# Start of the kernel: loading of the token weights and the first patch tile, the waits of the first projection, and PE filler counts in the expert phase

A Trainium2 kernel in raw Bass, reviewed for correctness before it was run.

## The reference

~~~python
import numpy as np
import jax
import jax.numpy as jnp
def _softmax(x, axis=-1):
    return jax.nn.softmax(x, axis=axis)
def _gelu(x):
    return jax.nn.gelu(x, approximate=True)
def _silu(x):
    return jax.nn.silu(x)
def _sigmoid(x):
    return jax.nn.sigmoid(x)
def _layernorm(x, axis=-1, eps=1e-05):
    m = jnp.mean(x, axis=axis, keepdims=True)
    v = jnp.var(x, axis=axis, keepdims=True)
    return (x - m) / jnp.sqrt(v + eps)
def _scatter_add(tgt, idx, src, axis=0):
    return tgt.at[idx].add(src)
def _segment_sum(src, seg, n):
    return jax.ops.segment_sum(src, seg, n)
kernel_name = 'mk_vit_tower_d1_tok_img768_r4_a71a41'
def setup_inputs(seed: int=0):
    np.random.seed(seed)
    _w = jnp.asarray
    def _rec_inputs():
        import jax
        import jax.numpy as jnp
        _rk = jax.random.key(seed)
        x = -0.00016672 + 0.999947 * jax.random.normal(jax.random.fold_in(_rk, 1), (32, 3, 96, 96), jnp.float32)
        return x
    x = _rec_inputs()
    def _L0_tok_setup():
        import jax, jax.numpy as jnp
        import numpy as np
        PH = PW = 16
        key = jax.random.key(seed)
        k1, k2, k3 = jax.random.split(key, 3)
        B, C, H, W_ = (64, 3, 96, 96)
        embed_dim = 192
        patch_dim = C * PH * PW
        x = jax.random.normal(k1, (B, C, H, W_), dtype=jnp.float32)
        W = jax.random.normal(k2, (embed_dim, patch_dim), dtype=jnp.float32) * 0.02
        b = jax.random.normal(k3, (embed_dim,), dtype=jnp.float32) * 0.02
        return {'x': x, 'W': W, 'b': b}
    _L0_tok_all = _L0_tok_setup()
    _L0_tok_in = {k: v for k, v in _L0_tok_all.items() if k in ('W', 'b')}
    del _L0_tok_all
    def _L0_attn_setup():
        import jax, jax.numpy as jnp
        import numpy as np
        EPS = 1e-05
        B, T, C = (8, 512, 192)
        H = 4 * C
        LAYER_ID, N_LAYER = (4, 12)
        def _ln(x, w, b):
            mu = x.mean(-1, keepdims=True)
            var = ((x - mu) ** 2).mean(-1, keepdims=True)
            return (x - mu) / jnp.sqrt(var + EPS) * w + b
        def _wkv_scan(w, k, v):
            a0 = jnp.zeros(k.shape[1:], k.dtype)
            b0 = jnp.zeros_like(a0)
            m0 = jnp.full_like(a0, -1e+38)
            def step(carry, kv):
                a, b, m = carry
                kt, vt = kv
                mm = jnp.maximum(m + w, kt)
                e1 = jnp.exp(m + w - mm)
                e2 = jnp.exp(kt - mm)
                return ((e1 * a + e2 * vt, e1 * b + e2, mm), (a, b, m))
            _, (A, Bd, M) = jax.lax.scan(step, (a0, b0, m0), (k, v))
            return (A, Bd, M)
        def bi_wkv(w, u, k, v):
            kt = jnp.swapaxes(k, 0, 1)
            vt = jnp.swapaxes(v, 0, 1)
            af, bf, mf = _wkv_scan(w, kt, vt)
            ab, bb, mb = _wkv_scan(w, kt[::-1], vt[::-1])
            ab, bb, mb = (ab[::-1], bb[::-1], mb[::-1])
            kk = kt + u
            M = jnp.maximum(jnp.maximum(mf, mb), kk)
            ef = jnp.exp(mf - M)
            eb = jnp.exp(mb - M)
            ec = jnp.exp(kk - M)
            y = (ef * af + eb * ab + ec * vt) / (ef * bf + eb * bb + ec)
            return jnp.swapaxes(y, 0, 1)
        key = jax.random.key(seed)
        ks = jax.random.split(key, 9)
        x = jax.random.normal(ks[0], (B, T, C), jnp.float32)
        r01 = LAYER_ID / (N_LAYER - 1)
        h = np.arange(C, dtype=np.float64)
        decay = (-5.0 + 8.0 * (h / (C - 1)) ** (0.7 + 1.3 * r01)).astype(np.float32)
        zigzag = ((np.arange(C) + 1) % 3 - 1).astype(np.float32) * 0.5
        first = (np.float32(np.log(0.3)) + zigzag).astype(np.float32)
        s = 0.02
        return {'x': x, 'ln1_w': jnp.ones((C,), jnp.float32), 'ln1_b': jnp.zeros((C,), jnp.float32), 'ln2_w': jnp.ones((C,), jnp.float32), 'ln2_b': jnp.zeros((C,), jnp.float32), 'decay': jnp.asarray(decay), 'first': jnp.asarray(first), 'Wk_a': s * jax.random.normal(ks[1], (C, C), jnp.float32), 'Wv_a': s * jax.random.normal(ks[2], (C, C), jnp.float32), 'Wr_a': s * jax.random.normal(ks[3], (C, C), jnp.float32), 'Wo_a': s * jax.random.normal(ks[4], (C, C), jnp.float32), 'Wk_f': s * jax.random.normal(ks[5], (H, C), jnp.float32), 'Wv_f': s * jax.random.normal(ks[6], (C, H), jnp.float32), 'Wr_f': s * jax.random.normal(ks[7], (C, C), jnp.float32)}
    _L0_attn_all = _L0_attn_setup()
    _L0_attn_in = {k: v for k, v in _L0_attn_all.items() if k in ('ln1_w', 'ln1_b', 'ln2_w', 'ln2_b', 'decay', 'first', 'Wk_a', 'Wv_a', 'Wr_a', 'Wo_a', 'Wk_f', 'Wv_f', 'Wr_f')}
    del _L0_attn_all
    def _L0_ffn_setup():
        import jax, jax.numpy as jnp
        import numpy as np
        B, N, D, H, E, HID, TOPK = (8, 197, 192, 12, 8, 768, 2)
        def _layernorm(x, w, b, eps=1e-05):
            mu = jnp.mean(x, axis=-1, keepdims=True)
            var = jnp.mean((x - mu) ** 2, axis=-1, keepdims=True)
            return (x - mu) * jax.lax.rsqrt(var + eps) * w + b
        key = jax.random.key(seed)
        ks = jax.random.split(key, 8)
        s = 0.02
        return {'x': jax.random.normal(ks[0], (B, N, D), jnp.float32), 'norm1_w': jnp.ones((D,), jnp.float32), 'norm1_b': jnp.zeros((D,), jnp.float32), 'qkv_w': jax.random.normal(ks[1], (3 * D, D), jnp.float32) * s, 'qkv_b': jnp.zeros((3 * D,), jnp.float32), 'proj_w': jax.random.normal(ks[2], (D, D), jnp.float32) * s, 'proj_b': jnp.zeros((D,), jnp.float32), 'norm2_w': jnp.ones((D,), jnp.float32), 'norm2_b': jnp.zeros((D,), jnp.float32), 'w_gate': jax.random.normal(ks[3], (D, E), jnp.float32) * s, 'W1': jax.random.normal(ks[4], (E, D, HID), jnp.float32) * s, 'b1': jnp.zeros((E, HID), jnp.float32), 'W2': jax.random.normal(ks[5], (E, HID, D), jnp.float32) * s, 'b2': jnp.zeros((E, D), jnp.float32)}
    _L0_ffn_all = _L0_ffn_setup()
    _L0_ffn_in = {k: v for k, v in _L0_ffn_all.items() if k in ('norm1_w', 'norm1_b', 'qkv_w', 'qkv_b', 'proj_w', 'proj_b', 'norm2_w', 'norm2_b', 'w_gate', 'W1', 'b1', 'W2', 'b2')}
    del _L0_ffn_all
    return {'x': x, 'L0_tok_W': _L0_tok_in['W'], 'L0_tok_b': _L0_tok_in['b'], 'L0_attn_ln1_w': _L0_attn_in['ln1_w'], 'L0_attn_ln1_b': _L0_attn_in['ln1_b'], 'L0_attn_ln2_w': _L0_attn_in['ln2_w'], 'L0_attn_ln2_b': _L0_attn_in['ln2_b'], 'L0_attn_decay': _L0_attn_in['decay'], 'L0_attn_first': _L0_attn_in['first'], 'L0_attn_Wk_a': _L0_attn_in['Wk_a'], 'L0_attn_Wv_a': _L0_attn_in['Wv_a'], 'L0_attn_Wr_a': _L0_attn_in['Wr_a'], 'L0_attn_Wo_a': _L0_attn_in['Wo_a'], 'L0_attn_Wk_f': _L0_attn_in['Wk_f'], 'L0_attn_Wv_f': _L0_attn_in['Wv_f'], 'L0_attn_Wr_f': _L0_attn_in['Wr_f'], 'L0_ffn_norm1_w': _L0_ffn_in['norm1_w'], 'L0_ffn_norm1_b': _L0_ffn_in['norm1_b'], 'L0_ffn_qkv_w': _L0_ffn_in['qkv_w'], 'L0_ffn_qkv_b': _L0_ffn_in['qkv_b'], 'L0_ffn_proj_w': _L0_ffn_in['proj_w'], 'L0_ffn_proj_b': _L0_ffn_in['proj_b'], 'L0_ffn_norm2_w': _L0_ffn_in['norm2_w'], 'L0_ffn_norm2_b': _L0_ffn_in['norm2_b'], 'L0_ffn_w_gate': _L0_ffn_in['w_gate'], 'L0_ffn_W1': _L0_ffn_in['W1'], 'L0_ffn_b1': _L0_ffn_in['b1'], 'L0_ffn_W2': _L0_ffn_in['W2'], 'L0_ffn_b2': _L0_ffn_in['b2']}
def reference(x, L0_tok_W, L0_tok_b, L0_attn_ln1_w, L0_attn_ln1_b, L0_attn_ln2_w, L0_attn_ln2_b, L0_attn_decay, L0_attn_first, L0_attn_Wk_a, L0_attn_Wv_a, L0_attn_Wr_a, L0_attn_Wo_a, L0_attn_Wk_f, L0_attn_Wv_f, L0_attn_Wr_f, L0_ffn_norm1_w, L0_ffn_norm1_b, L0_ffn_qkv_w, L0_ffn_qkv_b, L0_ffn_proj_w, L0_ffn_proj_b, L0_ffn_norm2_w, L0_ffn_norm2_b, L0_ffn_w_gate, L0_ffn_W1, L0_ffn_b1, L0_ffn_W2, L0_ffn_b2):
    import jax
    import jax.numpy as jnp
    def _L0_tok_ref(x, W, b):
        import jax, jax.numpy as jnp
        import numpy as np
        PH = PW = 16
        B, C, H, Wd = x.shape
        Hp, Wp = (H // PH, Wd // PW)
        patches = x.reshape(B, C, Hp, PH, Wp, PW)
        patches = patches.transpose(0, 2, 4, 1, 3, 5).reshape(B, Hp * Wp, C * PH * PW)
        return jnp.einsum('bnp,ep->bne', patches, W) + b
    def _L0_attn_ref(x, ln1_w, ln1_b, ln2_w, ln2_b, decay, first, Wk_a, Wv_a, Wr_a, Wo_a, Wk_f, Wv_f, Wr_f):
        import jax, jax.numpy as jnp
        import numpy as np
        EPS = 1e-05
        B, T, C = (8, 512, 192)
        H = 4 * C
        LAYER_ID, N_LAYER = (4, 12)
        def _ln(x, w, b):
            mu = x.mean(-1, keepdims=True)
            var = ((x - mu) ** 2).mean(-1, keepdims=True)
            return (x - mu) / jnp.sqrt(var + EPS) * w + b
        def _wkv_scan(w, k, v):
            a0 = jnp.zeros(k.shape[1:], k.dtype)
            b0 = jnp.zeros_like(a0)
            m0 = jnp.full_like(a0, -1e+38)
            def step(carry, kv):
                a, b, m = carry
                kt, vt = kv
                mm = jnp.maximum(m + w, kt)
                e1 = jnp.exp(m + w - mm)
                e2 = jnp.exp(kt - mm)
                return ((e1 * a + e2 * vt, e1 * b + e2, mm), (a, b, m))
            _, (A, Bd, M) = jax.lax.scan(step, (a0, b0, m0), (k, v))
            return (A, Bd, M)
        def bi_wkv(w, u, k, v):
            kt = jnp.swapaxes(k, 0, 1)
            vt = jnp.swapaxes(v, 0, 1)
            af, bf, mf = _wkv_scan(w, kt, vt)
            ab, bb, mb = _wkv_scan(w, kt[::-1], vt[::-1])
            ab, bb, mb = (ab[::-1], bb[::-1], mb[::-1])
            kk = kt + u
            M = jnp.maximum(jnp.maximum(mf, mb), kk)
            ef = jnp.exp(mf - M)
            eb = jnp.exp(mb - M)
            ec = jnp.exp(kk - M)
            y = (ef * af + eb * ab + ec * vt) / (ef * bf + eb * bb + ec)
            return jnp.swapaxes(y, 0, 1)
        Bn, Tn, Cn = x.shape
        h = _ln(x, ln1_w, ln1_b)
        k = h @ Wk_a.T
        v = h @ Wv_a.T
        sr = jax.nn.sigmoid(h @ Wr_a.T)
        y = bi_wkv(decay / Tn, first / Tn, k, v)
        x = x + sr * y @ Wo_a.T
        h = _ln(x, ln2_w, ln2_b)
        kf = jnp.square(jax.nn.relu(h @ Wk_f.T))
        x = x + jax.nn.sigmoid(h @ Wr_f.T) * (kf @ Wv_f.T)
        return x
    def _L0_ffn_ref(x, norm1_w, norm1_b, qkv_w, qkv_b, proj_w, proj_b, norm2_w, norm2_b, w_gate, W1, b1, W2, b2):
        import jax, jax.numpy as jnp
        import numpy as np
        B, N, D, H, E, HID, TOPK = (8, 197, 192, 12, 8, 768, 2)
        def _layernorm(x, w, b, eps=1e-05):
            mu = jnp.mean(x, axis=-1, keepdims=True)
            var = jnp.mean((x - mu) ** 2, axis=-1, keepdims=True)
            return (x - mu) * jax.lax.rsqrt(var + eps) * w + b
        Bx, Nx, C = x.shape
        hd = C // H
        scale = hd ** (-0.5)
        xn = _layernorm(x, norm1_w, norm1_b)
        qkv = (xn @ qkv_w.T + qkv_b).reshape(Bx, Nx, 3, H, hd).transpose(2, 0, 3, 1, 4)
        q, k, v = (qkv[0], qkv[1], qkv[2])
        attn = jax.nn.softmax(jnp.einsum('bhqd,bhkd->bhqk', q, k) * scale, axis=-1)
        o = jnp.einsum('bhqk,bhkd->bqhd', attn, v).reshape(Bx, Nx, C)
        x = x + (o @ proj_w.T + proj_b)
        xn2 = _layernorm(x, norm2_w, norm2_b).reshape(-1, C)
        T = xn2.shape[0]
        logits = xn2 @ w_gate
        top_vals, top_idx = jax.lax.top_k(logits, TOPK)
        gates = jax.nn.softmax(top_vals, axis=-1)
        gates_full = jnp.zeros((T, E), xn2.dtype).at[jnp.arange(T)[:, None], top_idx].add(gates)
        def body(acc, p):
            w1, bb1, w2, bb2, g = p
            h = jax.nn.gelu(xn2 @ w1 + bb1, approximate=False)
            return (acc + g[:, None] * (h @ w2 + bb2), None)
        moe_out, _ = jax.lax.scan(body, jnp.zeros_like(xn2), (W1, b1, W2, b2, gates_full.T))
        return x + moe_out.reshape(Bx, Nx, C)
    h = _L0_tok_ref(x, L0_tok_W, L0_tok_b)
    h = h + _L0_attn_ref(_layernorm(h, axis=-1), L0_attn_ln1_w, L0_attn_ln1_b, L0_attn_ln2_w, L0_attn_ln2_b, L0_attn_decay, L0_attn_first, L0_attn_Wk_a, L0_attn_Wv_a, L0_attn_Wr_a, L0_attn_Wo_a, L0_attn_Wk_f, L0_attn_Wv_f, L0_attn_Wr_f)
    h = h + _L0_ffn_ref(_layernorm(h, axis=-1), L0_ffn_norm1_w, L0_ffn_norm1_b, L0_ffn_qkv_w, L0_ffn_qkv_b, L0_ffn_proj_w, L0_ffn_proj_b, L0_ffn_norm2_w, L0_ffn_norm2_b, L0_ffn_w_gate, L0_ffn_W1, L0_ffn_b1, L0_ffn_W2, L0_ffn_b2)
    return h
_drawn_inputs = setup_inputs
def setup_inputs(seed=0):
    import zlib
    import numpy as np
    out = dict(_drawn_inputs(seed))
    spreads = {'L0_attn_ln1_w': (1.0, 0.6),
     'L0_attn_ln1_b': (0.0, 0.8),
     'L0_attn_ln2_w': (1.0, 0.6),
     'L0_attn_ln2_b': (0.0, 0.8),
     'L0_ffn_norm1_w': (1.0, 0.6),
     'L0_ffn_norm1_b': (0.0, 0.8),
     'L0_ffn_qkv_b': (0.0, 0.631),
     'L0_ffn_proj_b': (0.0, 0.581),
     'L0_ffn_norm2_w': (1.0, 0.6),
     'L0_ffn_norm2_b': (0.0, 2.0),
     'L0_ffn_b1': (0.0, 2.0),
     'L0_ffn_b2': (0.0, 0.815)}
    factors = {'L0_attn_decay': 8.0,
     'L0_attn_first': 31.191,
     'L0_attn_Wk_a': 8.0,
     'L0_attn_Wv_a': 8.0,
     'L0_attn_Wr_a': 8.0,
     'L0_attn_Wo_a': 8.0,
     'L0_attn_Wk_f': 3.219,
     'L0_attn_Wv_f': 2.953,
     'L0_attn_Wr_f': 8.0,
     'L0_ffn_qkv_w': 7.914,
     'L0_ffn_proj_w': 3.899,
     'L0_ffn_W1': 3.608}
    for name, (base, spread) in spreads.items():
        noise = np.random.default_rng([zlib.crc32(name.encode()), seed]).standard_normal(out[name].shape)
        drawn = base * np.exp(spread * noise) if base else spread * noise
        out[name] = jnp.asarray(drawn.astype(out[name].dtype))
    for name, factor in factors.items():
        out[name] = (out[name] * factor).astype(out[name].dtype)
    return out
~~~

## The kernel before

This version passed the check below.

Parts that the change does not touch are left out, as marked.

~~~python
from contextlib import ExitStack
import concourse.bass as bass
from concourse import mybir
F32 = mybir.dt.float32
I32 = mybir.dt.int32
U32 = mybir.dt.uint32
ALU = mybir.AluOpType
ACT = mybir.ActivationFunctionType
AX = mybir.AxisListType
B, NT, C = 32, 36, 192
TOK = B * NT
PD = 768
KP = PD // 128
G = 4
GI = B // G
GT = GI * NT
T = 128
TILES = TOK // T
C1 = C - 128
HID = 768
HB = HID // 128
NH, HD = 12, 16
HS = 3
NS = NH // HS
HW = HD + 1
SW = HS * HW
NR = C // 32
E = 8
MT = (2 * TOK + E * 127) // 128
FULL = 2 * TOK // 128
XW = 256 + E
EPS = 1e-5
FAR = -1e38
SPLIT = (0, 2, 4, 6, TILES)
BATCH = {"a": (0, 3, 5, 7, TILES), "2": SPLIT, "b": SPLIT, "g": SPLIT}
BT = 3
# ... lines 37 to 44 left out
def cuts(t, n):
    marks = sorted({T * t, T * t + T} | {x for x in range(0, TOK, n) if T * t < x < T * t + T})
    out = []
    for lo, hi in zip(marks, marks[1:]):
        a, b = lo - T * t, hi - T * t
        if a == 32 and b > 64:
            out += [(lo // n, 32, 64), (lo // n, 64, b)]
        else:
            out.append((lo // n, a, b))
    return out
WHOLE = 1.5 * 2.0 ** 30
WHOLE64 = 1.5 * 2.0 ** 29
CI = 16
IC = CI + CI // 2
PITCH = NT + 1
WL = IC * PITCH + 1
WS = WL + 1
WN = IC * NT
CONST = [("ident", 128), ("iota", 128), ("before", T), ("ones", T), ("head0", 8), ("head1", 4),
         ("slab", C), ("slot", MT + 1), ("token", TILES), ("spare", 1), ("keep", E * TILES),
         ("tile", TILES), ("power", 6)]
CHAN = ["ln1_w", "ln1_b", "ln2_w", "ln2_b", "n1_w", "n1_b", "n2_w", "n2_b", "decay", "first",
        "q_b", "k_b", "v_b"]
def offsets(parts):
    at, out = 0, {}
    for name, n in parts:
        out[name] = (at, n)
        at += n
    return out, at
CAT, CN = offsets(CONST)
VAT = {name: 2 * i for i, name in enumerate(CHAN)}
ORDER = """
tok:0 tok:1 tok:2 stats:a:0 apply:a:0 tok:3 tok:4 tok:5 turn:a:0 kvr:0:0 stats:a:1 apply:a:1 turn:a:1 kvr:0:1 wkv:0:0
wkv:0:1 kvr:1:0 wkv:0:2 kvr:1:1 sub:0:0 wexp:0:0 sub:0:1 sub:0:2 wexp:0:1 sub:0:3 wexp:0:2 wexp:0:3 wexp:0:4 wkv:0:3
kvr:2:1 tok:6 wkv:0:4 wkv:0:5 tok:7 tok:8 kvr:2:0 wexp:0:5 stats:a:2 stats:a:3 apply:a:2 apply:a:3 turn:a:2 turn:a:3
wkv:0:6 rc:0 wkv:0:7 kvr:0:2 kvr:0:3 wkv:1:0 wkv:1:1 kvr:2:2 wo:0 hx:0 wo:1 kvr:1:3 hx:1 sub:1:0 sub:1:1 wexp:1:0
wexp:1:1 wkv:1:2 stats:2:0 kvr:1:2 sub:1:2 wkv:1:3 wexp:1:2 sub:1:3 wexp:1:3 wexp:1:4 apply:2:0 turn:2:0 kvr:2:3
wexp:1:5 wkv:1:4 wkv:1:5 stats:2:1 kf:0:0 apply:2:1 kf:1:0 kf:2:0 wkv:1:6 rc:1 wkv:1:7 rv:0 rv:1 turn:2:1 wo:2 hx:2 ff:0 wo:3
hx:3 stats:2:2 stats:2:3 apply:2:2 apply:2:3 kf:0:1 kf:1:1 kf:2:1 turn:2:2 turn:2:3 stats:b:0 apply:b:0 turn:b:0 rv:2 rv:3
ff:1 kf:0:2 kf:1:2 kf:2:2 vt:0 stats:b:1 apply:b:1 turn:b:1 rv:4 qk:0 rv:5 spread:0:0 spread:1:0 kf:0:3 kf:1:3 kf:2:3 ff:2 stats:b:2
apply:b:2 turn:b:2 vl:0:0 vm:0:0 sc:0:0 sc:1:0 s:0 s:1 exp:0 exp:1 s:2 exp:2 s:3 s:4 s:5 exp:3 exp:4 rv:6 rv:7 exp:5
rv:8 ff:3 vt:1 pt:0 pt:1 vl:1:0 stats:b:3 qk:1 spread:1:1 spread:0:1 vt:2 apply:b:3 turn:b:3 pv:0 pv:1 pt:2 pt:3 ot:0
sc:0:1 s:6 sc:1:1 s:7 s:8 s:9 s:10 exp:6 exp:7 vm:1:0 qk:2 spread:1:2 s:11 spread:0:2 ot:1 pv:2 pv:3 vl:0:1 vl:1:1
exp:8 exp:9 exp:10 exp:11 vt:3 ot:2 sc:0:2 s:12 vm:0:1 vm:1:1 s:13 s:14 exp:12 exp:13 sc:1:2 s:15 s:16 s:17 pt:4 pt:5
qk:3 spread:0:3 ot:3 spread:1:3 pv:4 pv:5 pt:6 proj:0 stats:g:0 pt:7 ot:4 pv:6 ot:5 pv:7 vl:0:2 vl:1:2 apply:g:0
sc:0:3 s:18 exp:14 exp:15 exp:16 exp:17 s:19 s:20 s:21 vm:0:2 pt:8 pt:9 ot:6 ot:7 pv:8 exp:18 exp:19 exp:20 pv:9
proj:1 vm:1:2 exp:21 turn:g:0 sc:1:3 s:22 pt:10 stats:g:1 s:23 exp:22 vl:0:3 pt:11 ot:8 ot:9 exp:23 pv:10 pv:11 vl:1:3
logits:0 vm:0:3 ot:10 pt:12 apply:g:1 pt:13 base:0 proj:2 stats:g:2 ot:11 turn:g:1 vm:1:3 pv:12 pv:13 pt:14 pt:15
ot:12 ot:13 apply:g:2 pv:14 pv:15 turn:g:2 ot:14 ot:15 proj:3 stats:g:3 logits:1 logits:2 apply:g:3 base:1 base:2
base:3 turn:g:3 logits:3
"""
def schedule():
    return [tuple(int(x) if x.isdigit() and not (i == 1 and s[:5] in ("stats", "apply") or s[:4] == "turn" and i == 1) else x
                  for i, x in enumerate(s.split(":"))) for s in ORDER.split()]
FILL = "kvr:0:0=4 kvr:0:1=3 logits:2=3 turn:g:3=5 logits:3=3 rank=6 list=14 xt:0=5"
def fillers():
    return {s.split("=")[0]: int(s.split("=")[1]) for s in FILL.split()}
WKV_PARTS = 8
WARM = 4
TWICE = "2b"
ON_ACT = "a2 a3 20 21 22 23"
TOK_BY_ACT = range(5, TILES)
def kvr_blocks(w):
    return range(1) if w == 1 else range(2)
def kf_blocks(part):
    return range(2 * part, 2 * part + 2)
def jobs_of(step):
    kind, x = step[0], step[-1]
    if kind in ("tok", "rv"):
        return [(kind, x)]
    if kind == "turn":
        return [("turn", step[1], x, b) for b in range(2)]
    if kind == "sub":
        return [("sub", step[1], x, i) for i in range(3)]
    if kind == "kvr":
        return [("kvr", x, step[1], b) for b in kvr_blocks(step[1])]
    if kind == "wo":
        return [("wo", t) for t in tiles_of("2", x)]
    if kind == "kf":
        return [("kf", x, m) for m in kf_blocks(step[1])]
    if kind == "qk":
        return [("q", x), ("k", x), ("qk1", x)]
    if kind == "vt":
        return [("vt", t) for t in tiles_of("b", x)]
    if kind == "sc":
# ... lines 130 to 132 left out
    if kind == "proj":
        return [("proj", t) for t in tiles_of("g", x)]
    if kind == "logits":
        return [("lg", x)]
    return []
def moe_jobs():
    out = [("b1",), ("rank",), ("list",)]
    out += [("xt", 0), ("xt", 1), ("h", 0, 0), ("h", 0, 1)]
    for j in range(MT):
        if j + 1 < MT:
            out += [("h", j + 1, 0), ("h", j + 1, 1)]
        if j + 2 < MT:
            out.append(("xt", j + 2))
        out.append(("y", j))
    return out
def build(nc, xp, chan, const, tokw, tokb, kvrw, wow, kfw, rfw, vfw, qkvw, projw, projb, gatew,
          w1a, w1b, w2, b2, out):
    STEPS = schedule()
    JOBS = [j for s in STEPS for j in jobs_of(s)] + moe_jobs()
    NBANK = 8
    PLACE = {j: (n % NBANK, n // NBANK) for n, j in enumerate(JOBS)}
    LNS = [s[1:] for s in STEPS if s[0] == "stats"]
    APPLIED = [s[1:] for s in STEPS if s[0] == "apply"]
    BY_ACT = [s for s in APPLIED if f"{s[0]}{s[1]}" in ON_ACT.split()]
    BY_DVE = [s for s in APPLIED if s not in BY_ACT]
    TURNED = [s[1:] for s in STEPS if s[0] == "turn"]
    assert LNS and len(set(JOBS)) == len(JOBS)
    ctx = ExitStack()
    with ctx:
        def sb(name, shape, dt=F32):
            return ctx.enter_context(nc.sbuf_tensor(name, shape, dt))
        def sem(name):
            return ctx.enter_context(nc.semaphore(name))
        ARENA = 2 * E * HID + E * HB * C
# ... lines 167 to 172 left out
        K, KU, V, ER = ([carve(WS) for _ in range(2)] for _ in range(4))
        W, MF, MB, E1F, E1B, E2F, E2B, EVF, EVB = (carve(WS) for _ in range(9))
        P3 = carve(3 * WN)
        Z = [carve(WN) for _ in range(2)]
        TOKW = carve(KP * C)
        WOWODD = carve(C)
# ... lines 179 to 182 left out
        W2 = arena[:, 2 * E * HID:ARENA].rearrange("p (e n) -> p e n", e=E)
        patch = sb("patch", [128, G * KP * GT])
        XP = patch[:, :].rearrange("p (n k t) -> p n k t", n=TILES, k=KP)
        KW = GI * 2 * NT
        SG = GI // 2 * NH * NT
        HALFP = 2 * KW + SG
        KE = [patch[:, HALFP * i:HALFP * i + 2 * KW].rearrange("p (b n) -> p b n", b=2) for i in range(2)]
        SS = [patch[:, HALFP * i + 2 * KW:HALFP * (i + 1)].rearrange("p (q n) -> p q n", q=GI // 2) for i in range(2)]
        ffn = sb("ffn", [128, HB * BT * T + BT * C + 2 * HID])
        KF = ffn[:, 0:HB * BT * T].rearrange("p (m t) -> p m t", m=HB)
        TH = ffn[:, HB * BT * T:HB * BT * T + BT * C].rearrange("p (t c) -> p t c", t=BT)
        KFW = ffn[:, HB * BT * T + BT * C:].rearrange("p (b n) -> p b n", b=2)
        KVRW = sb("kvrw", [128, 2, 3 * C])
        WOW = sb("wow", [128, 2, C])
        rvw = sb("rvw", [128, 2 * HID])
        RFW = rvw[:, 0:2 * C].rearrange("p (b n) -> p b n", b=2)
        VFW = rvw[:, 2 * C:2 * C + HB * C].rearrange("p (m n) -> p m n", m=HB)
        QKVW = sb("qkvw", [128, 2, 3 * C])
        PROJW = sb("projw", [128, 2, C])
        OT0 = KVRW[:, :, :].rearrange("p b n -> p (b n)")
        MINUS = sb("minus", [128, 128])
        GATEW = sb("gatew", [128, 2, E])
        CH = sb("chans", [128, 2 * len(CHAN)])
        WU = sb("wu", [128, 4])
        KB = sb("kb", [128, NH + 1])
        PAR = KB[:, 4:6]
        CO = sb("consts", [128, CN])
        TOKB = sb("tokb_s", [T, C])
        H = sb("h", [T, TILES, C])
        X = sb("x", [T, TILES, C])
        XH = sb("xh", [T, 2 * BT, C])
        HT = sb("ht", [128, 2, TOK])
        ST = sb("st", [T, TILES, 6])
        MV = sb("mv", [T, TILES, 2])
        VA = sb("va", [T, 2, TILES])
        RS = sb("rs", [T, 2, TILES])
        NB = {k: sb("nb_" + k, [T, 2, TILES]) for k in "a2bg"}
        SHIFT = sb("shift", [T, TILES])
        QT = sb("qt", [128, 2, 2, GT + 32])
        KT = sb("kt", [128, 2, GT])
        VT = sb("vt", [T, BT, NH, HW])
        vs_ = sb("vs", [128, GI * NS * SW])
        VS = vs_[0:HS * NT, :].rearrange("p (i c) -> p i c", i=GI)
        MX = sb("mx", [128, 2, GI])
        RI = sb("ri", [128, 2, NH])
        PT = sb("pt", [108, 2, 512])
        O = sb("o", [128, 2, C])
        OT1 = sb("ot1", [128, TOK])
        OT = (OT0, OT1)
        LG = sb("lg", [T, TILES, E])
        TOP = sb("top", [T, TILES, E])
        TIX = sb("tix", [T, TILES, E], U32)
        banks = ctx.enter_context(nc.psum_tensor("banks", [128, NBANK, 512], F32))
        names = ["chan", "const", "tokw", "tokb", "kvrw", "wow", "kfw", "rfw", "vfw", "qkvw", "projw",
                 "gatew", "b2", "w1a", "w1b", "b1", "w2"]
        loaded = {n: sem("loaded_" + n) for n in names}
        patch_loaded = [sem(f"patch_loaded{t}") for t in range(TILES)]
        bank_full = [sem(f"bank_full{b}") for b in range(NBANK)]
        bank_free = [sem(f"bank_free{b}") for b in range(NBANK)]
# ... lines 242 to 304 left out
        def turned_(eng, kind, g):
            for b in range(2):
                taken(eng, ("turn", kind, g, b))
        def normalised(eng, step):
            if step in BY_ACT:
# ... lines 310 to 312 left out
        def xh_free(eng, kind, g):
            k = APPLIED.index((kind, g))
            earlier = [i for i in range(k) if APPLIED[i][1] % 2 == g % 2]
            if earlier:
                kk, gg = APPLIED[earlier[-1]]
                full(eng, ("turn", kk, gg, 1))
                if kk == "g":
                    eng.wait_ge(xh_stored[gg], 32)
# ... lines 321 to 347 left out
        def rcarve(n):
            rat[0] += n
            assert rat[0] <= G * KP * GT
            return patch[0:T, rat[0] - n:rat[0]]
        NC2 = 2 * TILES
        NACT = 8
        NDVE = (NC2 - NACT + 1) // 2
        ONEB = rcarve(NC2 * 64).rearrange("p (i b) -> p i b", b=64)
        RT, AA = (rcarve(NC2 * 2 * MT).rearrange("p (i a) -> p i a", a=2 * MT) for _ in range(2))
# ... lines 357 to 362 left out
        MK, TMP = (qcarve(2 * TILES * E)[0:T].rearrange("p (c e t) -> p c e t", c=2, e=E) for _ in range(2))
        M12, CUM, EXC, SF = (qcarve(TILES * E)[0:T] for _ in range(4))
        IXF, DD, TE, END, BASE, SL, AQ, BB = (qcarve(NC2)[0:T] for _ in range(8))
        TG = qcarve(NC2, "k")[0:T]
        HALF = qcarve(2 * MT, "k")[0:T]
        EJC = qcarve(MT * E, "k")[0:T].rearrange("p (j e) -> p j e", e=E)
        EJ = qcarve(MT, "k")[0:T]
        GF = rcarve(TILES * E).rearrange("p (t e) -> p t e", e=E)
        G1, G2 = (qcarve(TILES * E, "k")[0:T].rearrange("p (e t) -> p e t", e=E) for _ in range(2))
        assert MT <= 32 and 128 * 9 >= TOK
        fat = [0]
        def fcarve(n):
            fat[0] += n
            assert fat[0] <= ffn.shape[1]
            return ffn[:, fat[0] - n:fat[0]]
        XG = [vs_[:, XW * i:XW * (i + 1)] for i in range(3)]
        YG = [fcarve(C) for _ in range(2)]
        XT = [fcarve(256).rearrange("p (b t) -> p b t", b=2) for _ in range(2)]
        LST = fcarve(2 * MT)
        LT2 = fcarve(2 * MT).rearrange("p (a j) -> p a j", a=2)
        IG, IS, EJI = (fcarve(MT).bitcast(I32) for _ in range(3))
        USED = fcarve(1).bitcast(I32)
        HST = [fcarve(HID) for _ in range(2)]
        GB = OT0[:, 0:C]
        WE = [rvw[:, 0:HID + HID // 2 + HB], fcarve(HID + HID // 2 + HB)]
        v_dram = nc.dram_tensor("v_scratch", [TOK, NH * HW], F32).ap()
        xh_dram = nc.dram_tensor("xh_scratch", [TOK, XW], F32).ap()
        block = ctx.enter_context(nc.Block())
        @block.sync
        def _(sp):
            def load(name, dst, src):
                sp.dma_start(dst, src).then_inc(loaded[name], 16)
            load("tokw", TOKW, tokw)
            for t in range(TILES):
                sp.dma_start(XP[:, t], xp[t]).then_inc(patch_loaded[t], 16)
                if t == 0:
                    load("tokb", TOKB[:, :], tokb)
                    load("chan", CH[:, :], chan)
                if t == 1:
                    load("const", CO[:, :], const)
                if t == 3:
                    for b in range(2):
                        thirds = kvrw[:, b, :].rearrange("p (w c) -> p w c", w=3)
                        load("kvrw", KVRW[:, b, 0:3 * 128].rearrange("p (w c) -> p w c", w=3), thirds[:, :, 0:128])
                        load("kvrw", KVRW[:, b, 3 * 128:].rearrange("p (w c) -> p w c", w=3), thirds[:, :, 128:C])
            load("wow", WOW[:, 0, :], wow[:, 0, :])
            load("wow", WOW[0:C1, 1, :], wow[0:C1, 1, :])
            load("wow", WOWODD[C1:128, :], wow[C1:128, 1, :])
            load("kfw", KFW, kfw)
            load("rfw", RFW[:, 0, :], rfw[:, 0, :])
            load("rfw", RFW[0:C1, 1, :], rfw[0:C1, 1, :])
            load("vfw", VFW, vfw)
            for b in range(2):
                rows = 128 if b == 0 else C1
                thirds = qkvw[0:rows, b, :].rearrange("p (w c) -> p w c", w=3)
                load("qkvw", QKVW[0:rows, b, 0:256].rearrange("p (w c) -> p w c", w=2), thirds[:, 0:2, 0:128])
                load("qkvw", QKVW[0:rows, b, 256:384].rearrange("p (w c) -> p w c", w=2), thirds[:, 0:2, 128:C])
                load("qkvw", QKVW[0:rows, b, 384:], thirds[:, 2, :])
            load("qkvw", QKVW[C1:128, 1, 128:256], qkvw[C1:128, 1, C:C + 128])
            load("projw", PROJW[:, 0, :], projw[:, 0, :])
            load("projw", PROJW[0:C1, 1, :], projw[0:C1, 1, :])
            load("projw", PROJW[C1:C1 + 1, 1, :], projb[0:1, :])
            load("projw", PROJW[C1 + 1:128, 1, :], projw[C1 + 1:128, 1, :])
            load("gatew", GATEW[:, 0, :], gatew[:, 0, :])
            load("gatew", GATEW[0:C1, 1, :], gatew[0:C1, 1, :])
            wo_seen = n_experts = 0
            def experts(upto):
                nonlocal n_experts
                for e in range(n_experts, upto):
                    load("w1a", W1A[:, e, :], w1a[:, e, :])
                    for r in range(2):
                        load("w1b", W1B[C1 * r:C1 * (r + 1), e, :], w1b[0:C1, e, HID // 2 * r:HID // 2 * (r + 1)])
                    load("w2", W2[:, e, :], w2[:, e, :])
                if n_experts < E and upto == E:
                    load("b1", B1ROWS, w1b[C1, :, :].rearrange("e (m p) -> (e m) p", p=128))
                n_experts = upto
            for step in STEPS:
                kind, g = step[0], step[-1]
                if kind == "apply" and step[1] == "g":
                    normalised(sp, step[1:])
                    tiles = tiles_of("g", g)
                    rows = xh_dram[T * tiles[0]:T * tiles[-1] + T, :].rearrange("(t p) c -> p t c", p=T)
                    xh = XH[:, BT * (g % 2):BT * (g % 2) + len(tiles), :]
                    sp.dma_start(rows[:, :, 0:C], xh).then_inc(xh_stored[g], 16)
                    sp.dma_start(rows[:, :, C:256], xh[:, :, 128:C]).then_inc(xh_stored[g], 16)
                if kind == "vt":
                    sp.wait_ge(ones_set, 1)
                    tiles = tiles_of("b", g)
                    for t in tiles:
                        taken(sp, ("vt", t))
                    sp.dma_start(v_dram[T * tiles[0]:T * tiles[-1] + T, :].rearrange("(t p) c -> p t c", p=T),
                                 VT[:, 0:len(tiles), :, :].rearrange("p t h x -> p t (h x)")).then_inc(v_stored[g], 16)
                if kind == "vl":
                    half = step[1]
                    lo = GT * g + GT // 2 * half
                    for part in batches("b", lo, lo + GT // 2):
                        sp.wait_ge(v_stored[part], 16)
                    if g:
                        full(sp, ("pv", GI // 2 * (g - 1) + 2 * half + 1))
                    images = slice(4 * half, 4 * half + 4)
                    src = v_dram[GT * g:GT * (g + 1), :].rearrange("(i t) c -> t i c", t=NT)[:, images, :]
                    for h in range(HS):
                        sp.dma_start(VS[NT * h:NT * (h + 1), images, :], src).then_inc(v_loaded[2 * g + half], 16)
                    if half == 1:
                        experts(min(E, 4 + 2 * (g + 1)))
                if kind == "wo":
                    wo_seen += 1
                    if wo_seen == G:
                        full(sp, ("wo", TILES - 1))
                        full(sp, ("wo", TILES // 2))
                        experts(4)
                if kind == "pt" and g == 3 * (GI // 2) + 1:
                    full(sp, step)
                    load("b2", B2, b2[0:E, :].partition_broadcast(128))
            sp.wait_ge(gates_ready, 1)
            sp.dma_start(xh_dram[:, 256:XW].rearrange("(t p) e -> p t e", p=T), GF).then_inc(gates_stored, 16)
            sp.wait_ge(h_done, TILES)
            sp.dma_start(out[0:TOK, :].rearrange("(t p) c -> p t c", p=T), H[:, :, :]).then_inc(base_stored, 16)
            sp.wait_ge(index_ready, 1)
            sp.dma_start(out[TOK:TOK + 128, :], O[:, 0, :]).then_inc(base_stored, 16)
            sp.wait_ge(base_stored, 32)
            n_used = used(sp)
            def landed(a):
                if a >= MT:
                    sp.wait_ge(scattered, 16 * MT)
                    return
                with sp.If(n_used > a):
                    landed(a + 2)
                with sp.Else():
                    sp.wait_ge(scattered, 16 * a)
            landed(FULL)
        @block.gpsimd
        def _(pool):
# ... lines 496 to 517 left out
            pool.memset(VT[:, :, :, HD:HW], 1.0).then_inc(ones_set, 1)
            pool.wait_ge(loaded["const"], 16)
            pool.tensor_scalar(MINUS[:, :], const_("ident"), -1.0, 0.0, ALU.mult, ALU.add).then_inc(minus_ready, 1)
            nstat = 0
# ... lines 522 to 543 left out
            def gather(j):
                if j >= 3:
                    full(pool, ("xt", j - 3))
                    pool.wait_ge(gate_taken, j - 2)
                pool.indirect_dma_start(XG[j % 3], None, xh_dram[:, :],
# ... lines 549 to 583 left out
        def _(act):
            ch = Chain(act, act_step)
            A = act.activation
            act.wait_ge(loaded["chan"], 16)
            A(KB[:, NH:NH + 1], CH[:, 0:1], ACT.Tanh)
            act.wait_ge(cleared, 1)
            affine = {"a": ("ln1_w", "ln1_b"), "2": ("ln2_w", "ln2_b"), "b": ("n1_w", "n1_b"), "g": ("n2_w", "n2_b")}
            for step in STEPS:
                kind, g = step[0], step[-1]
                if kind == "apply" and step[1:] in BY_ACT:
                    act.wait_ge(nb_ready, APPLIED.index(step[1:]) + 1)
                    xh_free(act, step[1], g)
# ... lines 596 to 603 left out
                    ins.then_inc(xh_scaled, 1)
                if kind == "tok" and g in TOK_BY_ACT:
                    ps = full(act, step)
                    freed(A(H[:, g, :], ps[0:T, 0:C], ACT.Identity), step)
                if kind == "turn":
                    w, b_ = affine[step[1]]
                    tiles = tiles_of(step[1], g)
# ... lines 611 to 804 left out
        def _(dve):
            ch = Chain(dve, dve_step)
            TTR, TS, STT, CP, RED = dve.tensor_tensor, dve.tensor_scalar, dve.scalar_tensor_tensor, dve.tensor_copy, dve.tensor_reduce
            dve.memset(O[:, :, :], 0.0).then_inc(warm_ready, 1)
            dve.wait_ge(loaded["chan"], 16)
            dve.wait_ge(cleared, 1)
            ch.step(TS(WU[:, 0:4], CH[:, VAT["decay"]:VAT["decay"] + 4], 1.0 / NT, None, ALU.mult))
# ... lines 812 to 814 left out
            dve.sem_inc(wu_ready, 1)
            dve.wait_ge(loaded["const"], 16)
            ch.step(RED(PAR, const_("head0").rearrange("p (h e) -> p e h", e=2), AX.X, ALU.add))
            for b in range(2):
                TS(KB[:, 2 * b:2 * b + 2], PAR, CH[:, VAT["k_b"] + b:VAT["k_b"] + b + 1], None, ALU.mult).then_inc(kb_ready, 1)
            half = HALF.rearrange("p (a j) -> p a j", a=2)
            for a in range(2):
                ch.then(TS(half[:, a, :], const_("slot", T)[:, 0:MT], 64.0 * a, None, ALU.add))
            dve.wait_ge(loaded["tokb"], 16)
            def tok(t):
                ps = full(dve, ("tok", t))
# ... lines 826 to 945 left out
            def score(n):
                gg, r = divmod(n, NR)
                ps = full(dve, ("s", n))[:, 0:GI * NT].rearrange("p (h k) -> p h k", h=GI)
                ch.step(RED(MX[:, n % 2, :], ps, AX.X, ALU.max))
                if r == 0 and gg >= 2:
                    full(dve, ("pt", GI // 2 * (gg - 1) - 1))
                e = SS[gg % 2][:, :, 2 * NT * r:2 * NT * (r + 1)].rearrange("p q (h k) -> p q h k", h=2)
# ... lines 953 to 967 left out
            def base(g):
                sl = slice_of("g", g)
                ch.step(TTR(SHIFT[:, sl], NB["a"][:, 0, sl], NB["b"][:, 0, sl], ALU.add))
                for t in tiles_of("g", g):
                    STT(H[:, t, :], H[:, t, :], SHIFT[:, t:t + 1], X[:, t, :], ALU.add, ALU.add).then_inc(h_done, 1)
            def logits(g):
                tiles = tiles_of("g", g)
                ps = full(dve, ("lg", g))[0:T, 0:len(tiles) * E].rearrange("p (t e) -> p t e", e=E)
# ... lines 976 to 983 left out
            for step in STEPS:
                kind, x = step[0], step[-1]
                if kind == "tok" and x not in TOK_BY_ACT:
                    tok(x)
                elif kind == "stats":
# ... lines 989 to 1007 left out
                elif kind == "proj":
                    proj(x)
                elif kind == "logits":
                    logits(x)
            def te(x):
                return x.rearrange("p (t e) -> p t e", e=E)
# ... lines 1014 to 1026 left out
            taken(dve, ("b1",))
            ps = full(dve, ("rank",))
            ch.step(TS(TE[:, 0:E], ps[0:T, T:T + E], 63.5, WHOLE, ALU.add, ALU.add))
            ch.step(TS(TE[:, 0:E], TE[:, 0:E], WHOLE, None, ALU.subtract))
            ch.step(dve.tensor_tensor_scan(END[:, 0:E], const_("ones", T)[:, 0:E], TE[:, 0:E], 0.0, ALU.mult, ALU.add))
            ch.step(TTR(BASE[:, 0:E], END[:, 0:E], TE[:, 0:E], ALU.subtract))
            et = lambda x: x.rearrange("p (e t) -> p e t", e=E)
            freed(TTR(et(SF), et(ps[0:T, 0:TILES * E]), bc(BASE[:, 0:E].unsqueeze(2), [T, E, TILES]), ALU.add), ("rank",))
            taken(dve, ("rank",))
            ch.step(TTR(TMP, MK, bc(et(SF).unsqueeze(1), [T, 2, E, TILES]), ALU.mult))
            ch.step(RED(SL.rearrange("p (c t) -> p c t", c=2), TMP.rearrange("p c e t -> p c t e"), AX.X, ALU.add))
# ... lines 1038 to 1065 left out
            ch.then(dve.memset(O[:, 0, :], 0.0))
            ps = full(dve, ("list",))
            TS(IG[:, :], ps[:, 0:MT], -1.0, 0.0, ALU.add, ALU.max).then_inc(list_ready, 1)
            freed(CP(LST[:, 0:MT], ps[:, 0:MT]), ("list",))
            taken(dve, ("list",))
            ch.step(TS(LT2[:, 1, :], LST[:, 0:MT], 0.0, const_("spare"), ALU.is_equal, ALU.mult))
            ch.step(STT(IS[:, :], LST[:, 0:MT], -1.0, LT2[:, 1, :], ALU.add, ALU.add))
            dve.sem_inc(index_ready, 1)
            full(dve, ("rv", TILES - 1))
            dve.wait_ge(loaded["w1a"], 16 * E)
            dve.wait_ge(loaded["w1b"], 32 * E)
            weights(0)
            weights(1)
# ... lines 1079 to 1082 left out
            for j in range(2):
                take_gate(j)
            dve.wait_ge(loaded["b2"], 16)
            def gated(j):
                if j + 2 < MT:
# ... lines 1088 to 1095 left out
                ps = full(dve, ("y", j))
                freed(STT(YG[j % 2], ps[:, 0:C], LST[:, MT + j:MT + j + 1], GB, ALU.mult, ALU.add), ("y", j))
            for j in range(FULL):
                if j + 2 <= FULL:
                    take_gate(j + 2)
                gated(j)
            n_used = used(dve)
            def rest(a):
                if a < MT:
                    with dve.If(n_used > a):
                        for j in pair(a):
                            if j + 1 < MT:
                                take_gate(j + 1)
                            gated(j)
                        rest(a + 2)
            rest(FULL)
        @block.tensor
        def _(pe):
            ident = const_("ident")
            mm = pe.matmul
            def begin(job):
                b, n = PLACE[job]
                if n:
                    pe.wait_ge(bank_free[b], n)
                return banks[:, b, :]
            def end(ins, job):
                ins.then_inc(bank_full[PLACE[job][0]], 1)
            pe.wait_ge(warm_ready, 1)
            for _ in range(WARM):
                mm(banks[:, NBANK - 1, 0:2 * C], O[:, 0, 0:128], O[:, :, :].rearrange("p b c -> p (b c)"), start=True, stop=True)
            pe.wait_ge(loaded["tokw"], 16)
            tw = TOKW.rearrange("p (k c) -> p k c", k=KP)
            def over_channels(dst, moving, stationary):
                mm(dst, stationary[0], moving[0], start=True, stop=False)
                return mm(dst, stationary[1], moving[1], start=False, stop=True)
            def side_by_side(dst, moving, stationary, jobs):
                for ps, st in zip(dst, stationary):
                    mm(ps, st[0], moving[0], start=True, stop=False)
                for i, (ps, st, job) in enumerate(zip(dst, stationary, jobs)):
                    r = slice(C1 * i, C1 * (i + 1))
                    end(mm(ps, st[1][r], moving[1][r], start=False, stop=True), job)
            def w_(wt, lo, hi):
                return wt[:, 0, lo:hi], wt[:, 1, lo:hi]
            def h_(lo, hi):
                return HT[:, 0, lo:hi], HT[:, 1, lo:hi]
            filler = fillers()
            def keep_busy(ps, *step):
                for _ in range(filler.get(":".join(str(x) for x in step), 0)):
                    mm(ps[:, 0:C], ident, CO[:, 0:C], start=True, stop=True)
            seen = set()
            def need(*ns):
                for n in ns:
                    if n not in seen:
                        pe.wait_ge(loaded[n], 16 * {"kvrw": 4, "wow": 3, "qkvw": 7, "projw": 4, "rfw": 2, "gatew": 2}.get(n, 1))
                        seen.add(n)
            for step in STEPS:
                kind, g = step[0], step[-1]
                if kind == "tok":
                    pe.wait_ge(patch_loaded[g], 16)
                    ps = begin(("tok", g))
                    for k in range(KP):
                        ins = mm(ps[0:T, 0:C], XP[:, g, k, :], tw[:, k, :], start=(k == 0), stop=(k == KP - 1 and g not in TOK_BY_ACT))
                    if g in TOK_BY_ACT:
                        need("const", "tokb")
                        ins = mm(ps[0:T, 0:C], const_("ones", 1), TOKB[0:1, :], start=False, stop=True)
                    end(ins, ("tok", g))
                elif kind == "turn":
                    need("const")
                    for b in range(2):
                        job = ("turn", step[1], g, b)
                        ps = begin(job)
                        if b == 0:
                            keep_busy(ps, *step)
                            normalised(pe, step[1:])
                        rows = 128 if b == 0 else C1
                        for i in range(len(tiles_of(step[1], g))):
                            ins = pe.transpose(ps[0:rows, T * i:T * (i + 1)], XH[:, BT * (g % 2) + i, 128 * b:128 * b + rows], ident[0:T, 0:T])
                        end(ins, job)
                elif kind == "kvr":
                    if "kvrw" not in seen:
                        pe.wait_ge(weights_cleared, 1)
                    need("kvrw")
                    for w in step[1:2]:
                        for b in kvr_blocks(w):
                            ps = begin(("kvr", g, w, b))
                            if b == 0:
                                keep_busy(ps, *step)
                                for part in batches("a", GT * g, GT * (g + 1)):
                                    turned_(pe, "a", part)
                            at = 128 * w if b == 0 else 3 * 128 + C1 * (w // 2)
                            end(over_channels(ps[:, 0:GT], h_(GT * g, GT * (g + 1)), w_(KVRW, at, at + 128)), ("kvr", g, w, b))
                elif kind == "sub":
                    c, w = step[1:]
# ... lines 1189 to 1291 left out
                elif kind == "proj":
                    need("projw")
                    for i, t in enumerate(tiles_of("g", g)):
# ... lines 1295 to 1299 left out
                        end(over_channels(ps[0:T, 0:C], w_(PROJW, 0, C), [o[:, T * t:T * (t + 1)] for o in OT]), ("proj", t))
                elif kind == "logits":
                    need("gatew")
                    ps = begin(("lg", g))
# ... lines 1304 to 1307 left out
                    end(ins, ("lg", g))
            pe.wait_ge(loaded["b1"], 16)
            ps = begin(("b1",))
            end(pe.transpose(ps[:, 0:E * HB], B1ROWS, ident[0:E * HB, 0:E * HB]), ("b1",))
            ps = begin(("rank",))
            keep_busy(ps, "rank")
            pe.wait_ge(mask_ready, 1)
            mm(ps[0:T, 0:TILES * E], const_("before", T), M12[:, :], start=True, stop=False)
            pe.wait_ge(mask_ready, 2)
            mm(ps[0:T, 0:TILES * E], const_("ones", T), EXC[:, :], start=False, stop=True)
            end(mm(ps[0:T, T:T + E], const_("ones", T), CUM.rearrange("p (e t) -> p e t", e=E)[:, :, TILES - 1], start=True, stop=True), ("rank",))
            ps = begin(("list",))
            keep_busy(ps, "list")
            for i in range(NC2):
                if i == 0:
# ... lines 1323 to 1329 left out
                for a in range(2):
                    ins = mm(ps[64 * a:64 * a + 64, 0:MT], ONEB[:, i, :], RT[:, i, MT * a:MT * (a + 1)], start=(i == 0), stop=(i == NC2 - 1))
            end(ins, ("list",))
            for n, k in (("w1a", 1), ("w1b", 2), ("w2", 1)):
                pe.wait_ge(loaded[n], 16 * k * E)
            def tile_expert(j):
                return pe.value_load(EJI[0:1, j:j + 1], min_val=0, max_val=E - 1)
            def turn_tokens(j):
                ps = begin(("xt", j))
                keep_busy(ps, "xt", j)
                pe.wait_ge(gathered[j % 3], 16 * (j // 3 + 1))
                pe.transpose(ps[:, 0:128], XG[j % 3][:, 0:128], ident)
                end(pe.transpose(ps[:, 128:256], XG[j % 3][:, 128:256], ident), ("xt", j))
            def up(j):
                taken(pe, ("xt", j))
                if j == 0:
                    pe.wait_ge(index_ready, 1)
                pe.wait_ge(we_ready, j + 1)
                we, xt = WE[j % 2], XT[j % 2]
                ps = [begin(("h", j, i)) for i in range(2)]
                for m in range(HB):
                    mm(ps[m // 3][:, 128 * (m % 3):128 * (m % 3 + 1)], we[:, 128 * m:128 * (m + 1)], xt[:, 0, :], start=(m % 3 == 0), stop=False)
                for k in range(3):
                    for i in range(2):
                        r = slice(C1 * i, C1 * (i + 1))
                        ins = mm(ps[i][:, 128 * k:128 * (k + 1)], we[r, HID + 128 * k:HID + 128 * (k + 1)], xt[r, 1, :], start=False, stop=(k == 2))
                        if k == 2:
                            end(ins, ("h", j, i))
# ... lines 1358 to 1394 left out
EXPS = ("e2f", "e1f", "e2b", "e1b", "p", "r")
# ... lines 1396 to 1399 left out
def kernel(**inputs):
# ... lines 1401 to 1424 left out
    arrays = {
# ... lines 1426 to 1433 left out
        "b2": np.tile(a["L0_ffn_b2"], (TILES, 1)),
# ... lines 1435 to 1437 left out
    for name, v in arrays.items():
        data["in_" + name] = np.ascontiguousarray(v)
        args[name] = nc.dram_tensor("in_" + name, v.shape, F32, kind="ExternalInput").ap()
    args["out"] = nc.dram_tensor("out_0", (TOK + 128, C), F32, kind="ExternalOutput").ap()
# ... lines 1442 to 1445 left out
~~~

## The change

The first token projection should start before the whole `tokw` matrix and the whole of patch tile 0 have arrived. Both loads are cut into three pieces of two 128-row contraction blocks each, issued alternately. The tensor engine waits for piece after piece as its accumulation over `KP` proceeds. The filler matmuls ahead of the first two expert token transposes are raised to keep the PE clock up.

~~~diff
--- before.py
+++ after.py
@@ -95,9 +95,9 @@
 """
 def schedule():
     return [tuple(int(x) if x.isdigit() and not (i == 1 and s[:5] in ("stats", "apply") or s[:4] == "turn" and i == 1) else x
                   for i, x in enumerate(s.split(":"))) for s in ORDER.split()]
-FILL = "kvr:0:0=4 kvr:0:1=3 logits:2=3 turn:g:3=5 logits:3=3 rank=6 list=14 xt:0=5"
+FILL = "kvr:0:0=4 kvr:0:1=3 logits:2=3 turn:g:3=5 logits:3=3 rank=6 list=14 xt:0=11 xt:1=3"
 def fillers():
     return {s.split("=")[0]: int(s.split("=")[1]) for s in FILL.split()}
 WKV_PARTS = 8
 WARM = 4
@@ -391,11 +391,14 @@
         @block.sync
         def _(sp):
             def load(name, dst, src):
                 sp.dma_start(dst, src).then_inc(loaded[name], 16)
-            load("tokw", TOKW, tokw)
+            for k in range(0, KP, 2):
+                load("tokw", TOKW[:, C * k:C * (k + 2)], tokw[:, C * k:C * (k + 2)])
+                sp.dma_start(XP[:, 0, k:k + 2, :], xp[0, :, k:k + 2, :]).then_inc(patch_loaded[0], 16)
             for t in range(TILES):
-                sp.dma_start(XP[:, t], xp[t]).then_inc(patch_loaded[t], 16)
+                if t:
+                    sp.dma_start(XP[:, t], xp[t]).then_inc(patch_loaded[t], 16)
                 if t == 0:
                     load("tokb", TOKB[:, :], tokb)
                     load("chan", CH[:, :], chan)
                 if t == 1:
@@ -1122,9 +1125,8 @@
                 ins.then_inc(bank_full[PLACE[job][0]], 1)
             pe.wait_ge(warm_ready, 1)
             for _ in range(WARM):
                 mm(banks[:, NBANK - 1, 0:2 * C], O[:, 0, 0:128], O[:, :, :].rearrange("p b c -> p (b c)"), start=True, stop=True)
-            pe.wait_ge(loaded["tokw"], 16)
             tw = TOKW.rearrange("p (k c) -> p k c", k=KP)
             def over_channels(dst, moving, stationary):
                 mm(dst, stationary[0], moving[0], start=True, stop=False)
                 return mm(dst, stationary[1], moving[1], start=False, stop=True)
@@ -1150,11 +1152,15 @@
                         seen.add(n)
             for step in STEPS:
                 kind, g = step[0], step[-1]
                 if kind == "tok":
-                    pe.wait_ge(patch_loaded[g], 16)
+                    if g:
+                        pe.wait_ge(patch_loaded[g], 16)
                     ps = begin(("tok", g))
                     for k in range(KP):
+                        if g == 0 and k % 2 == 0:
+                            pe.wait_ge(loaded["tokw"], 8 * k + 16)
+                            pe.wait_ge(patch_loaded[0], 8 * k + 16)
                         ins = mm(ps[0:T, 0:C], XP[:, g, k, :], tw[:, k, :], start=(k == 0), stop=(k == KP - 1 and g not in TOK_BY_ACT))
                     if g in TOK_BY_ACT:
                         need("const", "tokb")
                         ins = mm(ps[0:T, 0:C], const_("ones", 1), TOKB[0:1, :], start=False, stop=True)
~~~

## The check

The check is the build for the chip, then a run in the instruction-level simulator with its race detector on. The run must end, and the outputs must be finite and agree with the reference within bounds. The ways it can end:

A. it passes
B. a data race: two accesses to the same memory (SBUF, PSUM or DRAM) that nothing orders, a PSUM bank conflict among them
C. a semaphore race: a wait that different increments can meet, or an increment or clear that is not ordered with a wait and can change what the wait sees
D. deadlock or hang: instructions wait on each other for ever, whether the build finds the cycle, the simulator stops, or the run times out
E. NaN or inf turns up in an output or on the way
F. wrong values: finite, but they differ from the reference by more than the check allows
G. a read of memory that was never written or still holds another tile's data, or an access out of bounds
H. the build refuses the kernel: no space, an operand or instruction that the hardware rules do not allow, or a check of the builder such as low-precision accumulation
I. the chip stops the program with an error

## The review, before the run

**Semaphores of the split loads (most risk).** SP now issues six DMAs back to back with no wait between them. Three add 16 each to `loaded["tokw"]`, and three add 16 each to `patch_loaded[0]`.

PE waits with `pe.wait_ge(loaded["tokw"], 8 * k + 16)` and `pe.wait_ge(patch_loaded[0], 8 * k + 16)` at k = 0, 2, 4, which gives 16, 32 and 48. The totals agree, since 3 × 16 = 48. The waits at 16 and 32 are the problem, because all three DMAs of one semaphore can be in flight together.

The Trainium skill's page "DMA: Bandwidth & Descriptors" says a DMA's 16 increments come one per SDMA engine as each finishes. It warns that two DMAs in flight on one semaphore can fill each other's count, and that completion is not FIFO per issuing queue.

Take 128 partitions, so 16 engines. Fifteen engines finish piece 0, and one of them also finishes piece 1. The count is 16, yet the sixteenth engine's share of piece 0 is still on its way. PE then reads `tw[:, 0, :]` or `XP[:, 0, 0, :]` before all its partitions have landed. The wait at 32 is open in the same way to piece 2. Only the wait at 48 names a unique set of increments.

**Does the kernel already rely on such waits?** In the lines shown it does not.
- `need` multiplies by the number of loads: `kvrw` 4, `wow` 3, `qkvw` 7.
- `w1a` and `w1b` are awaited at `16 * E` and `32 * E`, which are full totals.
- `base_stored` is awaited at 32 after two stores.
- Patches have one semaphore per tile, and `v_loaded` has one per half.
- `gathered[j % 3]` rotates over three semaphores, and `gather` waits for `("xt", j - 3)` before it uses one again.
- `scattered` is awaited at the total for the branch taken.

The old code had one DMA on each of `tokw` and `patch_loaded[0]`, awaited at 16. The partial waits are therefore new, and the checker's acceptance of the old version says nothing for them. A detector that treats DMAs of one queue as ordered would let them pass; that is the main way to A.

**Data ranges.** `TOKW[:, C*k:C*(k+2)]` covers columns 0–383, 384–767 and 768–1151, which is all of `KP * C` = 1152. `XP[:, 0, k:k+2, :]` covers blocks 0–5. Nothing is left unwritten, and the `if t:` guard skips only the old load of tile 0. `xp[0, :, k:k+2, :]` fits the shape implied by `XP[:, t]` from `xp[t]`. `tokw` was copied to a 2-D view, so its column slice should be legal.

**Later use of TOKW and patch.** PE reaches 48 on both semaphores before the last two matmuls of `tok:0`. Later reuse ordered behind PE completions is still ordered behind all six DMAs.

**Removed wait.** `pe.wait_ge(loaded["tokw"], 16)` stood before all steps. `tok:0` is first in `ORDER`, and its waits cover the other `tok` steps. Tiles 1–8 still wait on their own `patch_loaded[g]`.

**Deadlock.** SP issues these loads without waiting on anything, and 48 is reachable. Safe.

**Accumulation.** The waits sit between matmuls of one group. `start=(k == 0)` and the stop flag are unchanged. Safe.

**Fillers.** `xt:0=11` and the new `xt:1=3` match the key from `keep_busy(ps, "xt", j)`. They run after `begin`, on the same engine, and write columns 0–191 of the job's own bank. The two transposes then overwrite columns 0–255 before `end`. `ident` and `CO` have long been loaded. Only timing changes.

**Numerics.** Summation order is unchanged. If the detector were silent and the simulator completed DMAs out of order, an early read would show as unwritten memory.

Least trust: the waits at 16 and 32 on `loaded["tokw"]` and `patch_loaded[0]`.

Chances: A 0.24, B 0.07, C 0.63, D 0.01, E 0.01, F 0.01, G 0.01, H 0.02, I 0.00.

Forecast: C.

## The result

The version failed with a semaphore race.

~~~text
SemaphoreRace: PE (I-4364) waits for semaphore $102 loaded_tokw >= 16, which can be met by SP (I-52) (incremented it to 16) and also by SP (I-56) (incremented it to 48): on hardware the wait may pass after either.
~~~

## The repair

A later version passed the same check. Against the failing version:

~~~diff
--- before.py
+++ after.py
@@ -227,22 +227,23 @@
         RI = sb("ri", [128, 2, NH])
         PT = sb("pt", [108, 2, 512])
         O = sb("o", [128, 2, C])
         OT1 = sb("ot1", [128, TOK])
         OT = (OT0, OT1)
         LG = sb("lg", [T, TILES, E])
         TOP = sb("top", [T, TILES, E])
         TIX = sb("tix", [T, TILES, E], U32)
         banks = ctx.enter_context(nc.psum_tensor("banks", [128, NBANK, 512], F32))
-        names = ["chan", "const", "tokw", "tokb", "kvrw", "wow", "kfw", "rfw", "vfw", "qkvw", "projw",
+        names = ["chan", "const", "tokb", "kvrw", "wow", "kfw", "rfw", "vfw", "qkvw", "projw",
                  "gatew", "b2", "w1a", "w1b", "b1", "w2"]
         loaded = {n: sem("loaded_" + n) for n in names}
         patch_loaded = [sem(f"patch_loaded{t}") for t in range(TILES)]
+        first_loaded = [sem(f"first_loaded{i}") for i in range(KP // 2)]
         bank_full = [sem(f"bank_full{b}") for b in range(NBANK)]
         bank_free = [sem(f"bank_free{b}") for b in range(NBANK)]
         cleared = sem("cleared")
         weights_cleared = sem("weights_cleared")
         dve_step = sem("dve_step")
         act_step = sem("act_step")
         pool_step = sem("pool_step")
         wu_ready = sem("wu_ready")
         var_ready = sem("var_ready")
@@ -387,20 +388,20 @@
         WE = [rvw[:, 0:HID + HID // 2 + HB], fcarve(HID + HID // 2 + HB)]
         v_dram = nc.dram_tensor("v_scratch", [TOK, NH * HW], F32).ap()
         xh_dram = nc.dram_tensor("xh_scratch", [TOK, XW], F32).ap()
         block = ctx.enter_context(nc.Block())
         @block.sync
         def _(sp):
             def load(name, dst, src):
                 sp.dma_start(dst, src).then_inc(loaded[name], 16)
             for k in range(0, KP, 2):
-                load("tokw", TOKW[:, C * k:C * (k + 2)], tokw[:, C * k:C * (k + 2)])
-                sp.dma_start(XP[:, 0, k:k + 2, :], xp[0, :, k:k + 2, :]).then_inc(patch_loaded[0], 16)
+                sp.dma_start(TOKW[:, C * k:C * (k + 2)], tokw[:, C * k:C * (k + 2)]).then_inc(first_loaded[k // 2], 16)
+                sp.dma_start(XP[:, 0, k:k + 2, :], xp[0, :, k:k + 2, :]).then_inc(first_loaded[k // 2], 16)
             for t in range(TILES):
                 if t:
                     sp.dma_start(XP[:, t], xp[t]).then_inc(patch_loaded[t], 16)
                 if t == 0:
                     load("tokb", TOKB[:, :], tokb)
                     load("chan", CH[:, :], chan)
                 if t == 1:
                     load("const", CO[:, :], const)
                 if t == 3:
@@ -1152,20 +1153,19 @@
                         seen.add(n)
             for step in STEPS:
                 kind, g = step[0], step[-1]
                 if kind == "tok":
                     if g:
                         pe.wait_ge(patch_loaded[g], 16)
                     ps = begin(("tok", g))
                     for k in range(KP):
                         if g == 0 and k % 2 == 0:
-                            pe.wait_ge(loaded["tokw"], 8 * k + 16)
-                            pe.wait_ge(patch_loaded[0], 8 * k + 16)
+                            pe.wait_ge(first_loaded[k // 2], 32)
                         ins = mm(ps[0:T, 0:C], XP[:, g, k, :], tw[:, k, :], start=(k == 0), stop=(k == KP - 1 and g not in TOK_BY_ACT))
                     if g in TOK_BY_ACT:
                         need("const", "tokb")
                         ins = mm(ps[0:T, 0:C], const_("ones", 1), TOKB[0:1, :], start=False, stop=True)
                     end(ins, ("tok", g))
                 elif kind == "turn":
                     need("const")
                     for b in range(2):
                         job = ("turn", step[1], g, b)
~~~

## Which parts matter

Each of these was run through the same check:

- only the part of the repair at lines 240 to 240 (from `bank_full = [sem(f"bank_full{b}") for b in range(NBANK)]`) of the failing version: failed with a semaphore race, as before
- the repair without its part at lines 236 to 236 (from `names = ["chan", "const", "tokw", "tokb", "kvrw", "wow", "kfw", "rfw",`) of the failing version: passed the check

## Why

The fault is the partial waits, at 16 and at 32, on two semaphores that three DMAs each raise while all of them may be in flight. SP issues three pieces with `load("tokw", TOKW[:, C * k:C * (k + 2)], tokw[:, C * k:C * (k + 2)])` for k = 0, 2, 4. Each adds 16 to `loaded["tokw"]`, and no wait stands between them.

PE follows with `pe.wait_ge(loaded["tokw"], 8 * k + 16)`, which asks for 16, 32 and 48. The first two thresholds assume that the first 16 counts belong to the first piece and the next 16 to the second. Nothing in the program orders the completions, so any of the three DMAs may supply those counts.

The tool says this of the wait at 16, which is the one computed at k = 0. It "can be met by SP (I-52) (incremented it to 16) and also by SP (I-56) (incremented it to 48)". The increment to 48 is the third on that semaphore. A DMA whose data PE does not yet need can therefore satisfy the wait meant for the first piece.

The wait on `patch_loaded[0]` has the same form and the same three increments. The message names only `loaded_tokw`, so whether the checker would also have reported `patch_loaded[0]` is not shown. By the same arithmetic it is equally exposed.

The repair creates `first_loaded = [sem(f"first_loaded{i}") for i in range(KP // 2)]`, which is three semaphores. SP puts one `TOKW` piece and the matching `XP` piece on `first_loaded[k // 2]`, so each semaphore receives 2 × 16 = 32. PE waits with `pe.wait_ge(first_loaded[k // 2], 32)`.

That threshold is the full total of everything that ever raises the semaphore. It cannot be reached until both pieces have completed, and the order in which they complete no longer matters. This is a cure and not a way to quiet the checker: the load still overlaps the accumulation, and each wait now proves what the following two matmuls need.

The runs of parts agree. Adding only the semaphores, the part at line 240, "failed with a semaphore race, as before", because nothing used them. Leaving `"tokw"` in `names` while applying the rest passed, so taking it out only removes an unused semaphore. What remains is the declaration together with the changed SP increments and the changed PE waits. Those two uses were not run separately, but each is meaningless without the other.

The rest of the change has no part in the failure. The new filler counts `xt:0=11 xt:1=3`, the sliced DMA operands, the `if t:` guard and the removal of `pe.wait_ge(loaded["tokw"], 16)` are all untouched by the repair, and the repaired version passes.

A smaller edit would keep the old semaphores and wait once for 48 on each before the first matmul. By the same reasoning it is sound, but it gives up the overlap within `tok:0` (not run).

The evidence does not settle why the tool paired the first and third increments and left the second unnamed. It also does not show whether PE actually read unlanded bytes in the simulated run. The failure is about the ambiguity of the wait.

## On a chip

Yes, it could do harm: PE could start on `tw[:, 0, :]` or `XP[:, 0, 0, :]` while some partitions still hold old bytes, giving wrong sums with no error. The Trainium skill's page "DMA: Bandwidth & Descriptors" says that DMAs in flight on one semaphore can fill each other's count, and it reports stale partitions observed on trn2 from that cause. Whether this kernel would do so on a chip, and how often, is not shown.

## The review in hindsight

The review was right, and the deciding step was to set the new thresholds 16, 32 and 48 against three 16-count DMAs issued back to back. Its sentence "Only the wait at 48 names a unique set of increments" is the rule the repair restores with 32 of 32. The worked case of fifteen engines from piece 0 and one from piece 1 gave the mechanism.

Comparing with the kernel's other waits also helped. It showed that those in view used full totals, one semaphore per load, or, for `gathered`, a semaphore raised again after its earlier gather had been consumed, so the earlier pass proved nothing about partial waits with several DMAs in flight.

The review left 0.24 for a pass, in case the detector treated DMAs of one queue as ordered. The run shows that this detector does not treat the increments of these DMAs on one semaphore as ordered. No real flaw stands out. The points it closed on ranges, slicing, accumulation and fillers are borne out by the repaired version, which keeps all of them and passes.

## What to carry to other kernels

When one load is cut into pieces so that compute can start early, do not keep a single semaphore and wait for rising partial totals while several pieces can be in flight. DMAs from one queue need not complete in issue order, so a partial count does not say which piece has landed.

Give each piece, or each group that is needed together, its own semaphore, and wait for the full sum of its increments. Check this by listing every DMA that can be in flight on a semaphore at the time of each wait, leaving out one that is issued only after a wait for the counted ones: the threshold should be reachable only when all the listed ones are done.
